# Windowed attention with residual, then normalized 3x3 convolution with residual, per image

A Trainium2 kernel in raw Bass, and a series of changes to it. Each change is traced through the code, then its result is given.

For each of two images the kernel runs 32 attention units of eight 8x8 windows and then 16 convolution strips of eight rows, with the image held in `img`. The attention loop is software-pipelined through the stages G, B, C, D and R over three rotating buffers, and the convolution alternates two buffers by `par`. The tensor engine does projections, scores, weighting and convolution in PSUM; the scalar and vector engines evacuate, normalize and exponentiate; Pool does setup, the `g_lo` subtraction and residual adds; the sync engine moves data. Order between engines comes from semaphores: `after` turns a unit number into a threshold, and the scalar engine first adds `AHEAD` units to every counted semaphore so that waits on units before the first are met.

## The inputs

The reference program's inputs, by name, type and shape:

~~~text
x: float32 [2, 128, 128, 128]
L0_conv_ac_w: float32 [128]
L0_conv_ac_b: float32 [128]
L0_conv_qkv_w: float32 [384, 128]
L0_conv_proj_w: float32 [128, 128]
L0_conv_proj_b: float32 [128]
L1_conv_W: float32 [128, 128, 3, 3]
L1_conv_bias: float32 [128, 1, 1]
~~~

## The kernel

This version passes the check below.

~~~python
from contextlib import ExitStack
import concourse.bass as bass
from concourse import mybir
F32 = mybir.dt.float32
F16 = mybir.dt.float16
ALU = mybir.AluOpType
ACT = mybir.ActivationFunctionType
AX = mybir.AxisListType
P = 128
BATCH = 2
C = 128
SIDE = 128
PIX = SIDE * SIDE
HEADS, HD, WS = 16, 8, 8
WIN = WS * WS
GROUPS, GC = 32, 4
EPS = 1e-5
UW = 8
UT = UW * WIN
UCOL = UW * WS
ACROSS = SIDE // UCOL
UNITS = PIX // UT
HG, HJ = 4, 4
PAIRS = UW // 2
PARTS = 3
ROWS = HJ * HD * PARTS
MROWS = 2 * HJ
HP = HEADS // 2
VC = 4 * HD
BUFS = 3
G_MAX = 6.0
PAIR_MAX = 4096.0
QKV_SCALE = PAIR_MAX / (G_MAX * C)
CONV_SCALE = 256.0
TINY = 1e-12
CROWS = 8
CUNITS = SIDE // CROWS
HALO = CROWS + 2
WIDE = SIDE + 2
TAPS = 9
CHUNK = 4
AHEAD = 4
def build(nc, x, ac_w, ac_b, qkv_w, proj_w, proj_b, conv_w, conv_b, out):
    stackd = nc.dram_tensor("stack_scratch", [BUFS, 2, P, PARTS, UT], F16, kind="Internal").ap()
    maxd = nc.dram_tensor("max_scratch", [BUFS, PAIRS * HEADS, 2, P], F16, kind="Internal").ap()
    ctx = ExitStack()
    with ctx:
        def sb(name, shape, dt=F32):
            return ctx.enter_context(nc.sbuf_tensor(name, shape, dt))
        img = sb("img", [P, SIDE, SIDE])
        q_stack = sb("q_stack", [P, BUFS, HG, UT], F16)
        k_stack = sb("k_stack", [P, BUFS, HG, HJ, UT], F16)
        v_ext = sb("v_ext", [P, BUFS, UW, HP, VC])
        g_hi = sb("g_hi", [P, BUFS, UW, 2, WIN], F16)
        g_lo = sb("g_lo", [P, BUFS, UW, 2, WIN], F16)
        w_hi = sb("w_hi", [P, 3, P], F16)
        w_lo = sb("w_lo", [P, 3, P], F16)
        pw = sb("pw", [P, 2, P])
        c_hi = sb("c_hi", [P, TAPS, P], F16)
        c_lo = sb("c_lo", [P, TAPS, P], F16)
        ident = sb("ident", [P, P])
        share = sb("share", [P, P])
        ones = sb("ones", [2, P])
        vecs = sb("vecs", [P, 4])
        st = sb("st", [P, UNITS, 6])
        sc = sb("sc", [P, 24])
        cf = sb("cf", [P, 12])
        am = sb("am", [P, 8])
        ws = sb("ws", [P, 8])
        m_all = sb("m_all", [P, 2, HG, PAIRS, HJ])
        tick = sb("tick", [P, 1])
        m_pair = sb("m_pair", [PAIRS * HEADS, 2, P], F16)
        work = sb("work", [P, 6912])
        def part(at, n):
            return work[:, at:at + n]
        qk = part(0, 1024).bitcast(F16).rearrange("p (s t) -> p s t", s=4)
        probs = part(1024, 2 * 512).rearrange("p (s t) -> p s t", s=2)
        aff = part(2048, 512)
        gpre = part(2560, 512)
        g32 = part(3072, 512)
        rden = part(3584, 512)
        rsh = part(4096, 512)
        o_n = part(4608, 1024).rearrange("p (w a q) -> p w a q", w=UW, a=2)
        res = part(5632, 512)
        n16 = HALO * WIDE
        cx_hi = [part(i * 652, 650).bitcast(F16).rearrange("p (r c) -> p r c", r=HALO) for i in range(2)]
        cx_lo = [part(1304 + i * 652, 650).bitcast(F16).rearrange("p (r c) -> p r c", r=HALO) for i in range(2)]
        cx32 = part(2608, HALO * SIDE).rearrange("p (r c) -> p r c", r=HALO)
        c_out = [part(4096 + i * 1024, 1024).rearrange("p (r c) -> p r c", r=CROWS) for i in range(2)]
        raw_qkv = part(0, 384).rearrange("p (t c) -> p t c", t=3)
        raw_proj = part(384, 256).rearrange("p (a c r) -> p a c r", a=2, c=4)
        raw_conv = part(640, C * TAPS).rearrange("p (i k) -> p i k", k=TAPS)
        ps = ctx.enter_context(nc.psum_tensor("ps", [P, 8, 512], F32))
        S_B, ST_B, PV_B, GA, GB = 0, 2, 4, 6, 7
        m4 = sb("m4", [P, HJ])
        names = {}
        def sem(name, per=1):
            s = ctx.enter_context(nc.semaphore(name))
            names[name] = (s, per)
            return s
        aff_done = sem("aff_done"); gpre_done = sem("gpre_done"); g32_done = sem("g32_done")
        g_hi_done = sem("g_hi_done", 2); g_lo_done = sem("g_lo_done", 2)
        q_done = sem("q_done"); k_done = sem("k_done"); v_done = sem("v_done", 2)
        q_hi_done = sem("q_hi_done"); q_lo_done = sem("q_lo_done")
        k_hi_done = sem("k_hi_done"); k_lo_done = sem("k_lo_done")
        v_even_done = sem("v_even_done", 2); v_odd_done = sem("v_odd_done", 2)
        qk_sent = sem("qk_sent", 32); stack_in = sem("stack_in", 80)
        s_done = sem("s_done", 8); max_done = sem("max_done", 8)
        mt_done = sem("mt_done"); m_hi_done = sem("m_hi_done"); m_lo_done = sem("m_lo_done")
        m_sent = sem("m_sent", 16); m_in = sem("m_in", 16)
        st_done = sem("st_done", 8); exp_done = sem("exp_done", 8); pv_done = sem("pv_done", 8)
        rden_done = sem("rden_done", 2); rsh_done = sem("rsh_done", 2); o_done = sem("o_done", 2)
        proj_done = sem("proj_done"); res_done = sem("res_done"); x1_done = sem("x1_done")
        bn_done = sem("bn_done")
        chi_done = sem("chi_done"); cx_done = sem("cx_done"); clo_done = sem("clo_done")
        conv_done = sem("conv_done", 2); cev_done = sem("cev_done", 2); cadd_done = sem("cadd_done")
        out_done = sem("out_done", 16); next_in = sem("next_in", 16); nbn_done = sem("nbn_done")
        settled = sem("settled")
        w_in = sem("w_in"); x_in = [sem(f"x_in{i}") for i in range(4)]
        pool_set = sem("pool_set"); pe_step = sem("pe_step"); act_step = sem("act_step")
        dve_step = sem("dve_step"); coef_ready = sem("coef_ready"); pads_zero = sem("pads_zero")
        aggr_done = sem("aggr_done"); gmean_done = sem("gmean_done"); dev_done = sem("dev_done")
        gvar_done = sem("gvar_done"); var_done = sem("var_done"); root_done = sem("root_done")
        amax_done = sem("amax_done"); diag_done = sem("diag_done"); scaled_done = sem("scaled_done")
        COUNTED = [n for n in names if n not in (
            "settled w_in x_in0 x_in1 x_in2 x_in3 pool_set pe_step act_step dve_step coef_ready pads_zero "
            "amax_done diag_done scaled_done aggr_done gmean_done dev_done gvar_done var_done root_done".split())]
        def after(eng, s, unit, k=None):
            name = next(n for n, (h, _) in names.items() if h is s)
            per = names[name][1]
            eng.wait_ge(s, unit * per + (AHEAD * per + (per if k is None else k)))
            if eng is nc.sync:
                eng.sem_inc(settled, 1)
        def pixels(u):
            return (u // ACROSS) * WS, (u % ACROSS) * UCOL
        block = ctx.enter_context(nc.Block())
        def iterations(eng, b, one):
            def active(i):
                return {s for s, lead in (("G", 3), ("B", 2), ("C", 1), ("D", 0), ("R", -1))
                        if 0 <= i + lead < UNITS}
            first, turns = 1, (UNITS - 4) // BUFS
            for i in range(-3, first):
                one(i, i % BUFS, active(i))
            with eng.Fori(0, turns) as t:
                for k in range(BUFS):
                    one(t * BUFS + (first + k), (first + k) % BUFS, active(first))
            for i in range(first + turns * BUFS, UNITS + 1):
                one(i, i % BUFS, active(i))
        def conv_units(eng, b, one):
            one(0, 0, True, False)
            with eng.Fori(0, (CUNITS - 4) // 2) as t:
                one(t * 2 + 1, 1, False, False)
                one(t * 2 + 2, 0, False, False)
            for t in range(CUNITS - 3, CUNITS):
                one(t, t % 2, False, t == CUNITS - 1)
        def key_major(row, by_window=False):
            if by_window:
                return row.rearrange("p (w k) -> p k w", w=UW)
            return row.rearrange("p (k w) -> p k w", w=UW)
        def peeled(i, k):
            return isinstance(i, int) and i == k
        def before_last(t):
            return 1 if peeled(t, CUNITS - 2) else 0
        def v_heads(bank, parity):
            rows = slice(64 * parity, 64 * parity + 64)
            return ps[rows, bank, :].rearrange("p (w h e d) -> p w h e d", w=4, e=2, d=HD)[:, :, :, parity, :]
        A_SLOPE, A_OFF, A_MEAN, C_SLOPE, C_OFF = 0, 1, 2, 3, 4
        S_QKV, S_CONV, R_QKV, R_CONV, R_EXP = 0, 1, 2, 3, 4
        @block.sync
        def _(sp):
            sp.wait_ge(pool_set, 1)
            sp.dma_start(raw_qkv, qkv_w.rearrange("(t d) c -> d t c", t=3)).then_inc(w_in, 16)
            for a in range(2):
                sp.dma_start(raw_proj[:, a, :, 0:2 * HD], proj_w[:, a * 64:(a + 1) * 64].rearrange("o (c r) -> o c r", r=16)).then_inc(w_in, 16)
            sp.dma_start(raw_conv, conv_w.rearrange("o i h w -> o i (h w)")).then_inc(w_in, 16)
            for i, v in enumerate((ac_w, ac_b, proj_b)):
                sp.dma_start(vecs[:, i:i + 1], v.rearrange("(c a) -> c a", a=1)).then_inc(w_in, 16)
            sp.dma_start(vecs[:, 3:4], conv_b.rearrange("c a b -> c (a b)")).then_inc(w_in, 16)
            for i in range(4):
                sp.dma_start(img[:, 32 * i:32 * i + 32, :], x[0, :, 32 * i:32 * i + 32, :]).then_inc(x_in[i], 16)
            for b in range(BATCH):
                def one(i, m, on):
                    n = i + b * UNITS
                    if "B" in on:
                        d, mb = n + 2, (m + 2) % BUFS
                        after(sp, stack_in, d - 1)
                        for s in (q_lo_done, q_hi_done, k_hi_done, k_lo_done):
                            after(sp, s, d)
                        both = stackd[mb].rearrange("a r s t -> r a s t")
                        sp.dma_start(both[:, :, 0:2, :], qk[:, :, :].rearrange("p (a s) t -> p a s t", s=2)).then_inc(qk_sent, 16)
                        sp.dma_start(both[:, :, 2, :], qk[:, 1:3, :]).then_inc(qk_sent, 16)
                        after(sp, qk_sent, d)
                        after(sp, st_done, d - BUFS)
                        sp.dma_start(q_stack[0:ROWS, mb, :, :],
                                     stackd[mb, 0].rearrange("(g r) s t -> (r s) g t", g=HG)).then_inc(stack_in, 16)
                        k_rows = stackd[mb, 1].rearrange("(g j d) s t -> j (d s) g t", g=HG, j=HJ)
                        for j in range(HJ):
                            n_r = HD * PARTS
                            sp.dma_start(k_stack[n_r * j:n_r * j + n_r, mb, :, j, :], k_rows[j]).then_inc(stack_in, 16)
                    if "C" in on:
                        d, mb = n + 1, (m + 1) % BUFS
                        after(sp, m_in, d - 1)
                        after(sp, m_hi_done, d)
                        after(sp, m_lo_done, d)
                        sp.dma_start(maxd[mb], m_pair[:, :, :]).then_inc(m_sent, 16)
                        after(sp, m_sent, d)
                        after(sp, st_done, d - BUFS)
                        sp.dma_start(q_stack[ROWS:ROWS + MROWS, mb, :, :].rearrange("r g (p t) -> r (g p) t", p=PAIRS),
                                     maxd[mb].rearrange("(a j) s t -> (j s) a t", j=HJ)).then_inc(m_in, 16)
                iterations(sp, b, one)
                def conv_one(t, par, top, bottom):
                    n = t + b * CUNITS
                    row = t * CROWS
                    after(sp, cadd_done, n)
                    after(sp, out_done, n - 1)
                    sp.dma_start(out[b, :, bass.ds(row, CROWS), :], c_out[par][:, :, :]).then_inc(out_done, 16)
                    if b + 1 < BATCH and not top:
                        after(sp, chi_done, n)
                        after(sp, cx_done, n)
                        after(sp, next_in, t - 2)
                        sp.dma_start(img[:, bass.ds(row - CROWS, CROWS), :],
                                     x[b + 1, :, bass.ds(row - CROWS, CROWS), :]).then_inc(next_in, 16)
                        if bottom:
                            after(sp, next_in, t - 1)
                            sp.dma_start(img[:, bass.ds(row, CROWS), :],
                                         x[b + 1, :, bass.ds(row, CROWS), :]).then_inc(next_in, 16)
                conv_units(sp, b, conv_one)
            after(sp, out_done, BATCH * CUNITS - 1)
        @block.gpsimd
        def _(pool):
            g = nc.gpsimd
            g.memset(raw_proj, 0.0).then_inc(pool_set, 1)
            pool.wait_ge(pool_set, 1)
            g.memset(ident[:, :], 0.0).then_inc(pool_set, 1)
            pool.wait_ge(pool_set, 2)
            g.memset(share[:, :], 1.0 / GC).then_inc(pool_set, 1)
            pool.wait_ge(pool_set, 3)
            g.memset(ones[:, :], 1.0).then_inc(pool_set, 1)
            pool.wait_ge(pool_set, 4)
            g.memset(m4[ROWS:P, :], -PAIR_MAX).then_inc(pool_set, 1)
            pool.wait_ge(pool_set, 5)
            g.memset(m_all[:, 1, :, :, :], 0.0).then_inc(pool_set, 1)
            pool.wait_ge(pool_set, 6)
            g.affine_select(out=ident[:, :], in_=ident[:, :], compare_op=ALU.not_equal, fill=1.0,
                            base=0, pattern=[[-1, P]], channel_multiplier=1).then_inc(pool_set, 1)
            pool.wait_ge(pool_set, 7)
            sv = share[:, :].rearrange("p (a c) -> p a c", c=GC)
            g.affine_select(out=sv, in_=sv, compare_op=ALU.is_ge, fill=0.0,
                            base=0, pattern=[[-GC, GROUPS], [0, GC]], channel_multiplier=1).then_inc(pool_set, 1)
            pool.wait_ge(pool_set, 8)
            mv = m4[ROWS:P, :]
            g.affine_select(out=mv, in_=mv, compare_op=ALU.is_ge, fill=0.0,
                            base=0, pattern=[[-2, HJ]], channel_multiplier=1).then_inc(pool_set, 1)
            pool.wait_ge(pool_set, 9)
            g.affine_select(out=sv, in_=sv, compare_op=ALU.is_ge, fill=0.0,
                            base=GC - 1, pattern=[[GC, GROUPS], [0, GC]], channel_multiplier=-1).then_inc(pool_set, 1)
            pool.wait_ge(pool_set, 10)
            g.affine_select(out=mv, in_=mv, compare_op=ALU.is_ge, fill=0.0,
                            base=1, pattern=[[2, HJ]], channel_multiplier=-1).then_inc(pool_set, 1)
            pool.wait_ge(pool_set, 11)
            g.memset(k_stack[:, :, :, :, :].bitcast(F32), 0.0).then_inc(pool_set, 1)
            pool.wait_ge(pool_set, 12)
            g.memset(v_ext[:, :, :, :, :], 0.0).then_inc(pool_set, 1)
            pool.wait_ge(pool_set, 13)
            ve = v_ext[:, :, :, :, :].rearrange("p m w h v -> p (m w h) v")
            g.memset(ve[0:64, :, 2 * HD:3 * HD], 1.0).then_inc(pool_set, 1)
            pool.wait_ge(pool_set, 14)
            g.memset(ve[64:P, :, 3 * HD:4 * HD], 1.0).then_inc(pool_set, 1)
            pool.wait_ge(pool_set, 15)
            for b in range(BATCH):
                def one(i, m, on):
                    n = i + b * UNITS
                    if "R" in on:
                        d = n - 1
                        row, col = pixels(i - 1)
                        here = img[:, bass.ds(row, WS), bass.ds(col, UCOL)]
                        after(pool, res_done, d)
                        g.tensor_tensor(here, here, res.rearrange("p (r c) -> p r c", r=WS), ALU.add).then_inc(x1_done, 1)
                    if "G" in on:
                        d, mb = n + 3, m % BUFS
                        after(pool, g_hi_done, d)
                        for e in range(2):
                            g.tensor_tensor(g_lo[:, mb, :, e, :], g32.rearrange("p (w q) -> p w q", w=UW),
                                            g_hi[:, mb, :, e, :], ALU.subtract).then_inc(g_lo_done, 1)
                iterations(pool, b, one)
                def conv_one(t, par, top, bottom):
                    n = t + b * CUNITS
                    after(pool, cev_done, n)
                    g.tensor_tensor(c_out[par][:, :, :], c_out[par][:, :, :],
                                    img[:, bass.ds(t * CROWS, CROWS), :], ALU.add).then_inc(cadd_done, 1)
                conv_units(pool, b, conv_one)
        @block.scalar
        def _(act):
            a = nc.scalar
            for n in COUNTED:
                s, per = names[n]
                act.sem_inc(s, AHEAD * per)
            def root(k):
                act.wait_ge(var_done, k + 1)
                a.activation(sc[:, 5:6], sc[:, 4:5], ACT.Sqrt).then_inc(root_done, 1)
            act.wait_ge(pe_step, 3)
            a.copy(w_hi[:, :, :], ps[:, 0, 0:3 * P].rearrange("p (t d) -> p t d", t=3)).then_inc(act_step, 1)
            act.wait_ge(pe_step, 4)
            a.copy(pw[:, :, :], ps[:, 1, 0:2 * P].rearrange("p (t d) -> p t d", t=2)).then_inc(act_step, 1)
            for j in range(3):
                k0, k1 = 4 * j, min(4 * j + 4, TAPS)
                act.wait_ge(pe_step, 5 + j)
                a.copy(c_hi[:, k0:k1, :], ps[:, 2 + j, 0:(k1 - k0) * P].rearrange("p (t d) -> p t d", t=k1 - k0)).then_inc(act_step, 1)
            for b in range(BATCH):
                root(2 * b)
                def one(i, m, on):
                    n = i + b * UNITS
                    def exps(w):
                        after(act, st_done, n, w + 1)
                        after(act, pv_done, n, w - 1)
                        a.activation(probs[:, w % 2, :], ps[:, ST_B + w % 2, :], ACT.Exp,
                                     scale=ws[:, R_EXP:R_EXP + 1]).then_inc(exp_done, 1)
                    if "B" in on:
                        after(act, q_done, n + 2)
                        after(act, qk_sent, n + 1)
                        a.copy(qk[:, 1, :], ps[:, GA, :]).then_inc(q_hi_done, 1)
                        after(act, k_done, n + 2)
                        a.copy(key_major(qk[:, 2, :]), key_major(ps[:, GB, :], True)).then_inc(k_hi_done, 1)
                    if "D" in on:
                        exps(0)
                    for h in range(2):
                        if "B" in on:
                            mb = (m + 2) % BUFS
                            after(act, v_done, n + 2, h + 1)
                            after(act, pv_done, n + 2 - BUFS)
                            a.copy(v_ext[0:64, mb, 4 * h:4 * h + 4, :, 0:HD],
                                   v_heads(GA + h, 0)).then_inc(v_even_done, 1)
                        if "D" in on:
                            exps(1 + h)
                    if "D" in on:
                        exps(3)
                    if "R" in on:
                        after(act, proj_done, n - 1)
                        after(act, x1_done, n - 2)
                        a.activation(res.rearrange("p (r w c) -> p w r c", r=WS, w=UW),
                                     ps[:, GB, :].rearrange("p (w r c) -> p w r c", r=WS, w=UW), ACT.Identity,
                                     scale=ws[:, R_QKV:R_QKV + 1], bias=vecs[:, 2:3]).then_inc(res_done, 1)
                    if "D" in on:
                        exps(4)
                    if "G" in on:
                        row, col = pixels(i + 3)
                        if peeled(i, -3):
                            act.wait_ge(coef_ready, 2 * b + 1)
                        after(act, gpre_done, n + 2)
                        a.activation(aff.rearrange("p (r c) -> p r c", r=WS), img[:, bass.ds(row, WS), bass.ds(col, UCOL)],
                                     ACT.Identity, scale=cf[:, A_SLOPE:A_SLOPE + 1], bias=cf[:, A_OFF:A_OFF + 1]).then_inc(aff_done, 1)
                    if "D" in on:
                        exps(5)
                    if "C" in on:
                        after(act, mt_done, n + 1)
                        after(act, m_sent, n)
                        a.mul(m_pair[:, 0, :], ps[0:PAIRS * HEADS, GA, 0:P], 1.0 / PAIR_MAX).then_inc(m_hi_done, 1)
                    if "D" in on:
                        exps(6)
                    if "G" in on:
                        after(act, g32_done, n + 3)
                        after(act, v_done, n)
                        for e in range(2):
                            a.copy(g_hi[:, m % BUFS, :, e, :], g32.rearrange("p (w q) -> p w q", w=UW)).then_inc(g_hi_done, 1)
                    if "D" in on:
                        exps(7)
                iterations(act, b, one)
                root(2 * b + 1)
                def conv_one(t, par, top, bottom):
                    n = t + b * CUNITS
                    def high(t, n, par, r0, r1):
                        after(act, conv_done, n - 2)
                        a.activation(cx_hi[par][:, r0:r1, 1:1 + SIDE], img[:, bass.ds(t * CROWS - 1 + r0, r1 - r0), :],
                                     ACT.Identity, scale=cf[:, C_SLOPE:C_SLOPE + 1], bias=cf[:, C_OFF:C_OFF + 1]).then_inc(chi_done, 1)
                    if top:
                        act.wait_ge(coef_ready, 2 * b + 2)
                        high(t, n, par, 1, HALO)
                    if not bottom:
                        high(t + 1, n + 1, 1 - par, 0, HALO - before_last(t))
                    for c in range(2):
                        after(act, conv_done, n, c + 1)
                        after(act, out_done, n - 2)
                        a.activation(c_out[par][:, CHUNK * c:CHUNK * c + CHUNK, :],
                                     ps[:, 2 * par + c, :].rearrange("p (r c) -> p r c", r=CHUNK), ACT.Identity,
                                     scale=ws[:, R_CONV:R_CONV + 1], bias=vecs[:, 3:4]).then_inc(cev_done, 1)
                conv_units(act, b, conv_one)
        @block.vector
        def _(dve):
            v = nc.vector
            chain = [0]
            def link(ins):
                chain[0] += 1
                ins.then_inc(dve_step, 1)
                dve.wait_ge(dve_step, chain[0])
            dve.wait_ge(w_in, 16 * 8)
            v.tensor_reduce(am[:, 0:1], raw_qkv, AX.XY, ALU.max, apply_absolute_value=True).then_inc(amax_done, 1)
            v.tensor_reduce(am[:, 1:2], raw_conv, AX.XY, ALU.max, apply_absolute_value=True).then_inc(amax_done, 1)
            dve.wait_ge(pe_step, 1)
            link(v.tensor_reduce(am[0:2, 2:3], ps[0:2, 0, 0:P], AX.X, ALU.max))
            dve.wait_ge(pool_set, 7)
            v.tensor_scalar(am[0:2, 4:6], ident[0:2, 0:2], am[0:2, 2:3], None, ALU.mult).then_inc(diag_done, 1)
            dve.wait_ge(pe_step, 2)
            link(v.tensor_scalar(am[:, 6:8], ps[:, 0, 0:2], TINY, None, ALU.max))
            link(v.reciprocal(ws[:, 6:8], am[:, 6:8]))
            for col, src, f in ((S_QKV, ws[:, 6:7], QKV_SCALE), (S_CONV, ws[:, 7:8], CONV_SCALE),
                                (R_QKV, am[:, 6:7], 1.0 / QKV_SCALE), (R_CONV, am[:, 7:8], 1.0 / CONV_SCALE)):
                link(v.tensor_scalar(ws[:, col:col + 1], src, f, None, ALU.mult))
            link(v.tensor_scalar(ws[:, 5:6], ws[:, R_QKV:R_QKV + 1], HD ** -0.5, None, ALU.mult))
            link(v.tensor_tensor(ws[:, R_EXP:R_EXP + 1], ws[:, 5:6], ws[:, R_QKV:R_QKV + 1], ALU.mult))
            v.tensor_scalar(raw_qkv, raw_qkv, ws[:, S_QKV:S_QKV + 1], None, ALU.mult).then_inc(scaled_done, 1)
            v.tensor_scalar(raw_conv, raw_conv, ws[:, S_CONV:S_CONV + 1], None, ALU.mult).then_inc(scaled_done, 1)
            flat = img[:, :, :].rearrange("p r c -> p (r c)")
            for i in range(UNITS):
                dve.wait_ge(x_in[i // 8], 16)
                last = v.bn_stats(st[:, i, :], flat[:, i * UT:(i + 1) * UT])
            link(last)
            def norm(k):
                mean, var, gm, dev, gv, root, r, t0, t1 = (sc[:, j:j + 1] for j in (0, 1, 2, 3, 4, 5, 6, 7, 8))
                if k:
                    dve.wait_ge(root_done, k)
                v.bn_aggr(sc[:, 0:2], st[:, :, :].rearrange("p u s -> p (u s)")).then_inc(aggr_done, 1)
                dve.wait_ge(gmean_done, k + 1)
                link(v.tensor_copy(gm, ps[:, GA, 0:1]))
                link(v.tensor_tensor(t0, mean, gm, ALU.subtract))
                link(v.tensor_tensor(t1, t0, t0, ALU.mult))
                v.tensor_tensor(dev, t1, var, ALU.add).then_inc(dev_done, 1)
                dve.wait_ge(gvar_done, k + 1)
                v.tensor_scalar(gv, ps[:, GA, 1:2], EPS, None, ALU.add).then_inc(var_done, 1)
                dve.wait_ge(root_done, k + 1)
                link(v.reciprocal(r, root))
                link(v.tensor_tensor(t0, r, r, ALU.mult))
                link(v.tensor_tensor(t1, t0, gv, ALU.mult))
                link(v.tensor_scalar(t0, t1, -0.5, 1.5, ALU.mult, ALU.add))
                link(v.tensor_tensor(t1, r, t0, ALU.mult))
                link(v.tensor_copy(r, t1))
                return gm, r, t0, t1
            for c in range(3):
                if c == 0:
                    dve.wait_ge(act_step, 1)
                    link(v.tensor_tensor(w_lo[:, :, :], ps[:, 0, 0:3 * P].rearrange("p (t d) -> p t d", t=3), w_hi[:, :, :], ALU.subtract))
                k0, k1 = 4 * c, min(4 * c + 4, TAPS)
                dve.wait_ge(act_step, 3 + c)
                link(v.tensor_tensor(c_lo[:, k0:k1, :], ps[:, 2 + c, 0:(k1 - k0) * P].rearrange("p (t d) -> p t d", t=k1 - k0),
                                     c_hi[:, k0:k1, :], ALU.subtract))
            dve.wait_ge(pool_set, 15)
            for j in range(HJ):
                rows = k_stack[ROWS:ROWS + MROWS, :, :, j, :].rearrange("p m g t -> p (m g) t")
                link(v.tensor_scalar(rows, rows, m4[ROWS:ROWS + MROWS, j:j + 1], None, ALU.add))
            for b in range(BATCH):
                gm, r, t0, t1 = norm(2 * b)
                link(v.tensor_tensor(t0, r, vecs[:, 0:1], ALU.mult))
                link(v.tensor_tensor(t1, t0, gm, ALU.mult))
                link(v.tensor_tensor(sc[:, 9:10], vecs[:, 1:2], t1, ALU.subtract))
                link(v.tensor_tensor(cf[:, A_SLOPE:A_SLOPE + 1], t0, r, ALU.mult))
                link(v.tensor_tensor(cf[:, A_OFF:A_OFF + 1], sc[:, 9:10], r, ALU.mult))
                v.tensor_copy(cf[:, A_MEAN:A_MEAN + 1], gm).then_inc(coef_ready, 1)
                dve.wait_ge(coef_ready, 2 * b + 1)
                def one(i, m, on):
                    n = i + b * UNITS
                    def divide(d, h):
                        after(dve, pv_done, d, 4 * h + 4)
                        after(dve, o_done, d, h)
                        v.reciprocal(rden, ps[:, PV_B + h, :]).then_inc(rden_done, 1)
                        after(dve, rden_done, d, h + 1)
                        v.memset(tick[:, :], 0.0)
                        v.stream_shuffle(rsh, rden, [16 + j % 16 for j in range(32)]).then_inc(rsh_done, 1)
                        after(dve, rsh_done, d, h + 1)
                        after(dve, proj_done, d - 1)
                        v.tensor_tensor(o_n[:, 4 * h:4 * h + 4, :, :],
                                        ps[:, PV_B + h, :].rearrange("p (w a q) -> p w a q", w=4, a=2),
                                        rsh.rearrange("p (w a q) -> p w a q", w=4, a=2), ALU.mult).then_inc(o_done, 1)
                    def row_max(p):
                        for h in range(2):
                            after(dve, s_done, n + 1, 2 * p + h + 1)
                            if p == 0 and h == 0:
                                after(dve, mt_done, n)
                            v.tensor_reduce(m_all[:, 0, 2 * h:2 * h + 2, p, :],
                                            ps[:, S_B + h, :].rearrange("p (g j k) -> p g j k", g=2, k=WIN), AX.X,
                                            ALU.max).then_inc(max_done, 1)
                    if peeled(i, 0) and b:
                        after(dve, out_done, b * CUNITS - 1)
                    if "R" in on:
                        divide(n - 1, 1)
                    if "B" in on:
                        after(dve, q_hi_done, n + 2)
                        v.tensor_tensor(qk[:, 0, :], ps[:, GA, :], qk[:, 1, :], ALU.subtract).then_inc(q_lo_done, 1)
                        after(dve, k_hi_done, n + 2)
                        v.tensor_tensor(key_major(qk[:, 3, :]), key_major(ps[:, GB, :], True), key_major(qk[:, 2, :]),
                                        ALU.subtract).then_inc(k_lo_done, 1)
                    for p in range(PAIRS):
                        if "C" in on:
                            row_max(p)
                        if "B" in on and p < 2:
                            after(dve, v_done, n + 2, p + 1)
                            after(dve, pv_done, n + 2 - BUFS)
                            v.tensor_copy(v_ext[64:P, (m + 2) % BUFS, 4 * p:4 * p + 4, :, HD:2 * HD],
                                          v_heads(GA + p, 1)).then_inc(v_odd_done, 1)
                    if "G" in on:
                        row, col = pixels(i + 3)
                        after(dve, aff_done, n + 3)
                        after(dve, g32_done, n + 2)
                        v.scalar_tensor_tensor(out=gpre.rearrange("p (r c) -> p r c", r=WS),
                                               in0=img[:, bass.ds(row, WS), bass.ds(col, UCOL)],
                                               scalar=cf[:, A_MEAN:A_MEAN + 1],
                                               in1=aff.rearrange("p (r c) -> p r c", r=WS),
                                               op0=ALU.subtract, op1=ALU.mult).then_inc(gpre_done, 1)
                        after(dve, gpre_done, n + 3)
                        after(dve, g_lo_done, n + 2)
                        v.tensor_scalar(g32.rearrange("p (w r c) -> p r w c", w=UW, r=WS),
                                        gpre.rearrange("p (r w c) -> p r w c", r=WS, w=UW),
                                        0.0, G_MAX, ALU.max, ALU.min).then_inc(g32_done, 1)
                    if "D" in on:
                        divide(n, 0)
                    if "C" in on:
                        after(dve, m_hi_done, n + 1)
                        v.scalar_tensor_tensor(out=m_pair[:, 1, :], in0=ps[0:PAIRS * HEADS, GA, 0:P], scalar=1.0 / PAIR_MAX,
                                               in1=m_pair[:, 0, :], op0=ALU.mult, op1=ALU.subtract).then_inc(m_lo_done, 1)
                    if "R" in on:
                        row, col = pixels(i - 1)
                        after(dve, x1_done, n - 1)
                        v.bn_stats(st[:, bass.ds(i - 1, 1), :].rearrange("p a s -> p (a s)"),
                                   img[:, bass.ds(row, WS), bass.ds(col, UCOL)]).then_inc(bn_done, 1)
                iterations(dve, b, one)
                after(dve, bn_done, (b + 1) * UNITS - 1)
                gm, r, t0, t1 = norm(2 * b + 1)
                link(v.tensor_copy(cf[:, C_SLOPE:C_SLOPE + 1], r))
                link(v.tensor_tensor(t0, gm, r, ALU.mult))
                v.tensor_scalar(cf[:, C_OFF:C_OFF + 1], t0, -1.0, None, ALU.mult).then_inc(coef_ready, 1)
                dve.wait_ge(coef_ready, 2 * b + 2)
                for buf in cx_hi + cx_lo:
                    v.memset(buf[:, :, 0:WIDE:WIDE - 1], 0.0).then_inc(pads_zero, 1)
                for buf in (cx_hi[0], cx_lo[0]):
                    v.memset(buf[:, 0, 1:1 + SIDE], 0.0).then_inc(pads_zero, 1)
                def conv_one(t, par, top, bottom):
                    n = t + b * CUNITS
                    def low(t, n, par, r0, r1):
                        rows = cx32[:, r0:r1, :]
                        after(dve, clo_done, n - 1)
                        v.tensor_scalar(rows, img[:, bass.ds(t * CROWS - 1 + r0, r1 - r0), :],
                                        cf[:, C_SLOPE:C_SLOPE + 1], cf[:, C_OFF:C_OFF + 1], ALU.mult, ALU.add).then_inc(cx_done, 1)
                        after(dve, cx_done, n)
                        after(dve, chi_done, n)
                        after(dve, conv_done, n - 2)
                        if r1 < HALO:
                            for buf in (cx_hi[par], cx_lo[par]):
                                v.memset(buf[:, HALO - 1, 1:1 + SIDE], 0.0).then_inc(pads_zero, 1)
                        v.tensor_tensor(cx_lo[par][:, r0:r1, 1:1 + SIDE], rows, cx_hi[par][:, r0:r1, 1:1 + SIDE],
                                        ALU.subtract).then_inc(clo_done, 1)
                    if top:
                        low(t, n, par, 1, HALO)
                    if not bottom:
                        low(t + 1, n + 1, 1 - par, 0, HALO - before_last(t))
                    if b + 1 < BATCH and not top:
                        strip_stats(t - 1)
                        if bottom:
                            strip_stats(t)
                def strip_stats(s):
                    after(dve, next_in, s)
                    for half in range(2):
                        last = v.bn_stats(st[:, bass.ds(s * 2 + half, 1), :].rearrange("p a s -> p (a s)"),
                                          img[:, bass.ds(s * CROWS + half * 4, 4), :])
                    last.then_inc(nbn_done, 1)
                conv_units(dve, b, conv_one)
                if b + 1 < BATCH:
                    after(dve, nbn_done, CUNITS - 1)
        @block.tensor
        def _(pe):
            t_ = nc.tensor
            pe.wait_ge(pool_set, 11)
            pe.wait_ge(amax_done, 2)
            t_.transpose(ps[0:2, 0, 0:P], am[:, 0:2], ident[:, :]).then_inc(pe_step, 1)
            pe.wait_ge(diag_done, 1)
            t_.matmul(ps[:, 0, 0:2], ones[:, :], am[0:2, 4:6], start=True, stop=True).then_inc(pe_step, 1)
            pe.wait_ge(scaled_done, 1)
            for k in range(3):
                mm = t_.transpose(ps[:, 0, k * P:(k + 1) * P], raw_qkv[:, k, :], ident[:, :])
            mm.then_inc(pe_step, 1)
            for k in range(2):
                mm = t_.transpose(ps[:, 1, k * P:(k + 1) * P], raw_proj[:, k, :, :].rearrange("p c r -> p (c r)"), ident[:, :])
            mm.then_inc(pe_step, 1)
            pe.wait_ge(scaled_done, 2)
            for k in range(TAPS):
                mm = t_.transpose(ps[:, 2 + k // 4, (k % 4) * P:(k % 4 + 1) * P], raw_conv[:, :, k], ident[:, :])
                if k % 4 == 3 or k == TAPS - 1:
                    mm.then_inc(pe_step, 1)
            def norm(k):
                pe.wait_ge(aggr_done, k + 1)
                t_.matmul(ps[:, GA, 0:1], share[:, :], sc[:, 0:1], start=True, stop=True).then_inc(gmean_done, 1)
                pe.wait_ge(dev_done, k + 1)
                t_.matmul(ps[:, GA, 1:2], share[:, :], sc[:, 3:4], start=True, stop=True).then_inc(gvar_done, 1)
            def three(o, lhs_hi, lhs_lo, rhs_hi, rhs_lo, first=True, last=True):
                t_.matmul(o, lhs_hi, rhs_hi, start=first, stop=False)
                t_.matmul(o, lhs_lo, rhs_hi, start=False, stop=False)
                return t_.matmul(o, lhs_hi, rhs_lo, start=False, stop=last)
            for b in range(BATCH):
                norm(2 * b)
                def one(i, m, on):
                    n = i + b * UNITS
                    def project(which, bank, event):
                        mb = (m + 2) % BUFS
                        three(ps[:, bank, :], w_hi[:, which, :], w_lo[:, which, :],
                              g_hi[:, mb, :, 0, :], g_lo[:, mb, :, 0, :]).then_inc(event, 1)
                    def v_rows(h):
                        mb = (m + 2) % BUFS
                        bank = GA + h
                        if h == 0:
                            after(pe, q_lo_done, n + 2)
                        else:
                            after(pe, k_lo_done, n + 2)
                        for w in range(4 * h, 4 * h + 4):
                            twice = [g[:, mb, w, :, :].rearrange("p e q -> p (e q)") for g in (g_hi, g_lo)]
                            o = ps[:, bank, (w % 4) * P:(w % 4 + 1) * P]
                            mm = three(o, twice[0], twice[1], w_hi[:, 2, :], w_lo[:, 2, :])
                        mm.then_inc(v_done, 1)
                    def keys(buf, rows, g, j0, j1, w):
                        return k_stack[rows, buf, g, j0:j1, :].rearrange("r j (k w) -> r (j k) w", w=UW)[:, :, w]
                    def scores(p):
                        mb = (m + 1) % BUFS
                        for h in range(2):
                            after(pe, max_done, n + 1, 2 * p + h - 1)
                            for gg in range(2):
                                for w in range(2):
                                    win = 2 * p + w
                                    tok = slice(win * WIN, (win + 1) * WIN)
                                    mm = t_.matmul(ps[64 * w:64 * w + 64, S_B + h, gg * 256:gg * 256 + 256],
                                                   q_stack[0:ROWS, mb, 2 * h + gg, tok],
                                                   keys(mb, slice(0, ROWS), 2 * h + gg, 0, HJ, win), start=True, stop=True)
                            mm.then_inc(s_done, 1)
                    def scores_t(w):
                        tok = slice(w * WIN, (w + 1) * WIN)
                        after(pe, exp_done, n, w - 1)
                        for hp in range(HP):
                            g, j = hp // 2, 2 * (hp % 2)
                            mm = t_.matmul(ps[:, ST_B + w % 2, hp * WIN:(hp + 1) * WIN],
                                           keys(m, slice(0, ROWS + MROWS), g, j, j + 2, w),
                                           q_stack[0:ROWS + MROWS, m, g, tok], start=True, stop=True)
                        mm.then_inc(st_done, 1)
                    def weigh(w):
                        after(pe, exp_done, n, w + 1)
                        if w % 4 == 0:
                            after(pe, o_done, n - 1, w // 4 + 1)
                        for hp in range(HP):
                            a, c = hp // 4, hp % 4
                            col = (w % 4) * P + a * WIN
                            mm = t_.matmul(ps[32 * c:32 * c + 32, PV_B + w // 4, col:col + WIN],
                                           v_ext[:, m, w, hp, :], probs[:, w % 2, hp * WIN:(hp + 1) * WIN],
                                           start=True, stop=True)
                        mm.then_inc(pv_done, 1)
                    def output(d):
                        after(pe, o_done, d)
                        for a in range(2):
                            mm = t_.matmul(ps[:, GB, :], pw[:, a, :], o_n[:, :, a, :], start=(a == 0), stop=(a == 1))
                        mm.then_inc(proj_done, 1)
                    if "B" in on:
                        after(pe, g_hi_done, n + 2)
                        after(pe, g_lo_done, n + 2)
                        after(pe, m_lo_done, n)
                        project(0, GA, q_done)
                        after(pe, res_done, n - 2)
                        project(1, GB, k_done)
                    for w in range(UW):
                        if "C" in on and w < PAIRS:
                            if w == 0:
                                after(pe, stack_in, n + 1)
                            scores(w)
                        if "D" in on:
                            if w == 0:
                                after(pe, m_in, n)
                            scores_t(w)
                            if w > 0:
                                weigh(w - 1)
                        if "B" in on and w < 2:
                            v_rows(w)
                        if "R" in on and w == 2:
                            if "B" in on:
                                after(pe, v_even_done, n + 2)
                                after(pe, v_odd_done, n + 2)
                            output(n - 1)
                        if "C" in on and w == 4:
                            after(pe, max_done, n + 1)
                            if "B" in on:
                                after(pe, v_even_done, n + 2, 1)
                                after(pe, v_odd_done, n + 2, 1)
                            t_.transpose(ps[:, GA, 0:P], m_all[:, :, :, :, :].rearrange("p e g a j -> p (e g a j)"),
                                         ident[:, :]).then_inc(mt_done, 1)
                    if "D" in on:
                        weigh(UW - 1)
                iterations(pe, b, one)
                norm(2 * b + 1)
                def conv_one(t, par, top, bottom):
                    n = t + b * CUNITS
                    after(pe, chi_done, n)
                    after(pe, clo_done, n)
                    if top:
                        pe.wait_ge(pads_zero, 8 * b + 6)
                    if bottom:
                        pe.wait_ge(pads_zero, 8 * b + 8)
                    for c in range(2):
                        after(pe, cev_done, n - 2, c + 1)
                        for k in range(TAPS):
                            rows = slice(CHUNK * c + k // 3, CHUNK * c + k // 3 + CHUNK)
                            cols = slice(k % 3, k % 3 + SIDE)
                            mm = three(ps[:, 2 * par + c, :], c_hi[:, k, :], c_lo[:, k, :],
                                       cx_hi[par][:, rows, cols], cx_lo[par][:, rows, cols],
                                       first=(k == 0), last=(k == TAPS - 1))
                        mm.then_inc(conv_done, 1)
                conv_units(pe, b, conv_one)
_INS = ["x", "L0_conv_ac_w", "L0_conv_ac_b", "L0_conv_qkv_w", "L0_conv_proj_w", "L0_conv_proj_b",
        "L1_conv_W", "L1_conv_bias"]
_OUT = ((2, 128, 128, 128), "float32")
def kernel(**inputs):
    import numpy as _np
    import concourse.bacc as _bacc
    from concourse import mybir as _mybir
    from concourse.bass_utils import run_bass_kernel_spmd as _run
    nc = _bacc.Bacc("TRN2", target_bir_lowering=False, num_devices=1)
    arrays, args = {}, []
    for name in _INS:
        a = _np.ascontiguousarray(inputs[name])
        arrays[f"in_{name}_dram"] = a
        args.append(nc.dram_tensor(f"in_{name}_dram", a.shape, _mybir.dt.from_np(a.dtype), kind="ExternalInput").ap())
    shape, dtype = _OUT
    args.append(nc.dram_tensor("out_0_dram", shape, _mybir.dt.from_np(_np.dtype(dtype)), kind="ExternalOutput").ap())
    build(nc, *args)
    r = _run(nc, [arrays], core_ids=[0])
    return r.results[0]["out_0_dram"]
~~~

## The check

Each version is built for the chip and then run in the instruction-level simulator with its race detector on. The run must end, and the outputs must be finite and agree with the reference within bounds. A version can fail by a data race (a PSUM bank conflict among them), a semaphore race, a deadlock, NaN or inf, wrong values, a read of memory that it has not written, or a refusal by the build. The simulator fills memory that was never written with NaN and refuses most reads of bytes that still belong to an earlier tile.

## Change 1, to the kernel above

~~~diff
--- before.py
+++ after.py
@@ -543,7 +543,7 @@
                         after(dve, conv_done, n - 2)
                         if r1 < HALO:
                             for buf in (cx_hi[par], cx_lo[par]):
-                                v.memset(buf[:, HALO - 1, 1:1 + SIDE], 0.0).then_inc(pads_zero, 1)
+                                v.memset(buf[:, HALO - 1, :], 0.0).then_inc(pads_zero, 1)
                         v.tensor_tensor(cx_lo[par][:, r0:r1, 1:1 + SIDE], rows, cx_hi[par][:, r0:r1, 1:1 + SIDE],
                                         ALU.subtract).then_inc(clo_done, 1)
                     if top:
~~~

The change widens the two `memset` calls that zero row `HALO - 1` of `cx_hi[par]` and `cx_lo[par]` from columns `1:1 + SIDE` to all `WIDE` columns. Two things are to be checked: whether the earlier `memset` of the pad columns is ordered before this second write of them, and whether every matmul that read those pad columns has finished once `conv_done` for `n - 2` is met.

Four calls `v.memset(buf[:, :, 0:WIDE:WIDE - 1], 0.0)` write the pad columns and two row-0 calls follow, which brings `pads_zero` to 8b + 6. The tensor engine passes `pe.wait_ge(pads_zero, 8 * b + 6)` in its top unit before any convolution matmul of that image. The widened call runs only where `r1 < HALO`, which is unit t = 15 with `par` = 1, and `after(dve, conv_done, n - 2)` stands in front of it. That wait needs unit 13's matmuls, which come behind the top unit's wait, so the first write of columns 0 and 129 is complete before the second.

Odd units use buffer 1, so unit 13 is its last reader before unit 15. For b = 0 the threshold is 13*2 + 8 + 2 = 36: 8 from the scalar engine and 28 from units 0 to 13. Each increment sits on a chunk's last matmul, and matmuls complete in program order, so the reads are over.

The scalar engine fills rows 0 to 8 there, never row 9. Unit 15's matmuls wait for `pads_zero` at 8b + 8, which counts both widened writes.

Verdict: it passes the check.

Result: the version passed the check.

## Change 2, to the kernel above

~~~diff
--- before.py
+++ after.py
@@ -212,7 +212,6 @@
                     n = t + b * CUNITS
                     row = t * CROWS
                     after(sp, cadd_done, n)
-                    after(sp, out_done, n - 1)
                     sp.dma_start(out[b, :, bass.ds(row, CROWS), :], c_out[par][:, :, :]).then_inc(out_done, 16)
                     if b + 1 < BATCH and not top:
                         after(sp, chi_done, n)
~~~

The change removes the sync engine's wait on `out_done` for unit `n - 1` before it issues the output DMA of unit `n`. Two things are to be checked: whether the scalar engine's wait on `out_done` for `n - 2` still proves that the DMA reading `c_out[par]` has finished, and whether `cadd_done` alone orders the new DMA after the last write of `c_out[par]`.

`out_done` counts 16 per unit and the scalar engine first adds 64, so `after(act, out_done, n - 2)` at n = 2 asks for 0*16 + 64 + 16 = 80. Unit 0's DMA reads `c_out[0]`, unit 1's reads `c_out[1]`, and unit 2 writes `c_out[0]` again. On sync the wait left before unit 1's DMA is `after(sp, cadd_done, n)`. That follows from `cev_done` for unit 1, where the scalar engine's `out_done` threshold is 64, met by its own increments. Both DMAs can therefore be in flight on one semaphore.

The page "DMA: Bandwidth & Descriptors" of the Trainium skill states that the SDMA engines post their increments independently, so a later DMA's early completions can fill an earlier one's count. The value 80 can be reached with increments from unit 1 while unit 0 is unfinished. The wait no longer identifies unit 0.

`cadd_done` comes from Pool's add, the last write of `c_out[par]` in its unit, so the second place holds, but it orders only the new DMA's start. The scalar engine's wait is a semaphore race, and its `activation` can overwrite `c_out[0]` during the read.

Verdict: it fails with a semaphore race.

Result: the version failed with a semaphore race.

~~~text
SemaphoreRace: Activation (I-2029) waits for semaphore $139 out_done >= 80, which can be met by SP (I-416) (incremented it to 80) and also by SP (I-436) (incremented it to 96): on hardware the wait may pass after either.
~~~

## Change 3, to the kernel above

~~~diff
--- before.py
+++ after.py
@@ -254,12 +254,9 @@
             pool.wait_ge(pool_set, 9)
             g.affine_select(out=sv, in_=sv, compare_op=ALU.is_ge, fill=0.0,
                             base=GC - 1, pattern=[[GC, GROUPS], [0, GC]], channel_multiplier=-1).then_inc(pool_set, 1)
-            pool.wait_ge(pool_set, 10)
             g.affine_select(out=mv, in_=mv, compare_op=ALU.is_ge, fill=0.0,
                             base=1, pattern=[[2, HJ]], channel_multiplier=-1).then_inc(pool_set, 1)
-            pool.wait_ge(pool_set, 11)
             g.memset(k_stack[:, :, :, :, :].bitcast(F32), 0.0).then_inc(pool_set, 1)
-            pool.wait_ge(pool_set, 12)
             g.memset(v_ext[:, :, :, :, :], 0.0).then_inc(pool_set, 1)
             pool.wait_ge(pool_set, 13)
             ve = v_ext[:, :, :, :, :].rearrange("p m w h v -> p (m w h) v")
~~~

The change removes the Pool engine's waits on `pool_set` at 10, 11 and 12, so two `affine_select` calls and the `memset` calls of `k_stack` and `v_ext` issue without waits between them. Two things are to be checked: whether those four instructions touch disjoint bytes, and whether the tensor engine's wait on `pool_set` at 11 is met only by the increments it was written for.

The four instructions write `share`, `m4`, `k_stack` and `v_ext`, four separate `sb` tensors, so their bytes are disjoint. They are the tenth to thirteenth increments of `pool_set`. Each Q7 core runs its instructions in order and an instruction completes when all eight cores are done, so the eleventh increment is the second `m4` select's and `pe.wait_ge(pool_set, 11)` keeps its meaning. Both places hold.

The break is in which core serves which partitions. The second select on `share` covers 128 partitions, and core 6 reads 96-111. The select on `mv` starts at `ROWS` = 96, and shares are counted from there, so core 0 reads 96-111. With `pool.wait_ge(pool_set, 10)` gone, core 0 finishes its share of `share` and starts `m4` while core 6 still reads `share` on those partitions. Two cores read the same sixteen partitions at once, which is the data race.

A second fault follows: the `k_stack` `memset` spans all partitions, so core 6 can write 96-111 while core 0 still writes `m4`. It is met later because that `memset` is issued after the `m4` select.

Verdict: it fails with a data race.

Result: the version failed with a data race.

~~~text
RaceCondition: Serialization hazard (Pool instruction with Q7 core 6 reading SBUF partitions 96-111 then Pool instruction with Q7 core 0 reading SBUF partitions 96-111): the earlier instruction is Pool instruction #15 and engine Pool is only synchronized with Pool instructions through #14 when the current instruction issues; two Q7 cores both reading, or both writing, the same 16 SBUF partitions at the same time can corrupt data and hang the Pool engine (seen on trn2 hardware). Make the Pool engine wait for the earlier instruction's completion before it issues the current one.
Earlier instruction:
[cut]
~~~

## Change 4, to the kernel above

~~~diff
--- before.py
+++ after.py
@@ -243,7 +243,6 @@
             pool.wait_ge(pool_set, 6)
             g.affine_select(out=ident[:, :], in_=ident[:, :], compare_op=ALU.not_equal, fill=1.0,
                             base=0, pattern=[[-1, P]], channel_multiplier=1).then_inc(pool_set, 1)
-            pool.wait_ge(pool_set, 7)
             sv = share[:, :].rearrange("p (a c) -> p a c", c=GC)
             g.affine_select(out=sv, in_=sv, compare_op=ALU.is_ge, fill=0.0,
                             base=0, pattern=[[-GC, GROUPS], [0, GC]], channel_multiplier=1).then_inc(pool_set, 1)
~~~

The change removes the Pool engine's wait on `pool_set` at 7, between the `affine_select` on `ident` and the first one on `share`. Two things are to be checked: whether the vector engine's wait on `pool_set` at 7 still proves that `ident` is complete, and whether the `affine_select` on `share` depends on nothing that the `ident` instruction writes.

The select on `ident` is the seventh increment of `pool_set` and the first select on `share` the eighth; `pool.wait_ge(pool_set, 6)` stands before both. Each Q7 core starts an instruction only after its own share of the one before, and an instruction completes when all eight cores are done. The `share` select therefore cannot complete before the `ident` select, and the seventh increment belongs to `ident`. `dve.wait_ge(pool_set, 7)` before the read of `ident[0:2, 0:2]` still proves the identity complete, and the tensor engine waits for 11.

The `share` select reads and writes only `sv`, a view of `share`, whose earlier writer is the third Pool instruction, the `memset` to 1.0 / `GC`. The wait at 6 covers it. No byte of `ident` appears.

The pair also keeps the cores apart. Both selects span 128 partitions from partition 0, so core k serves partitions 16k to 16k + 15 in each, and no two cores meet on one group. The next instruction, on `mv` from partition 96, stands behind `pool.wait_ge(pool_set, 8)`, which requires both selects complete.

Verdict: it passes the check.

Result: the version passed the check.

## Change 5, to the kernel above

~~~diff
--- before.py
+++ after.py
@@ -212,7 +212,6 @@
                     n = t + b * CUNITS
                     row = t * CROWS
                     after(sp, cadd_done, n)
-                    after(sp, out_done, n - 1)
                     sp.dma_start(out[b, :, bass.ds(row, CROWS), :], c_out[par][:, :, :]).then_inc(out_done, 16)
                     if b + 1 < BATCH and not top:
                         after(sp, chi_done, n)
@@ -530,7 +529,7 @@
                 for buf in cx_hi + cx_lo:
                     v.memset(buf[:, :, 0:WIDE:WIDE - 1], 0.0).then_inc(pads_zero, 1)
                 for buf in (cx_hi[0], cx_lo[0]):
-                    v.memset(buf[:, 0, 1:1 + SIDE], 0.0).then_inc(pads_zero, 1)
+                    v.memset(buf[:, 0, :], 0.0).then_inc(pads_zero, 1)
                 def conv_one(t, par, top, bottom):
                     n = t + b * CUNITS
                     def low(t, n, par, r0, r1):
~~~

The change removes the sync engine's `out_done` wait for `n - 1` before the output DMA, and widens the `memset` of row 0 in `cx_hi[0]` and `cx_lo[0]` to all columns. Two things are to be checked: whether the row `memset` is ordered after the pad-column `memset` of the same bytes, and whether `out_done` for `n - 2` still proves `c_out[par]` free.

The pad call `v.memset(buf[:, :, 0:WIDE:WIDE - 1], 0.0)` writes columns 0 and 129 of all ten rows, in `cx_hi[0]` first. Three more pad calls follow, then `v.memset(buf[:, 0, :], 0.0)`, which now writes columns 0 to 129 of row 0 in `cx_hi[0]`. The last vector wait, `dve.wait_ge(coef_ready, 2 * b + 2)`, stands before the first pad call, and `pads_zero` is waited on only by the tensor engine. Two writes of the same bytes of `work` have no wait between them, which is a data race. Both store zero, so a chip would hold zero either way; here the race detector's rule alone is broken.

At n = 2 the scalar engine's `out_done` threshold is 0*16 + 64 + 16 = 80. Unit 1's output DMA can now be in flight with unit 0's, and increments of either can make up 80, so `c_out[0]` is not proven free: a second fault. It is met later, because that wait stands behind `conv_done` for unit 2, and the tensor engine's top unit waits for `pads_zero` at 6, all six `memset` calls.

Verdict: it fails with a data race.

Result: the version failed with a data race.

~~~text
RaceCondition: Single-core race (core 0)
WRITE(work) without proper synchronization with prior op WRITE(work) which is DVE instruction #856, but this WRITE is only synchronized with DVE instructions through #855.
Prior Instruction I-3635 : DVE Memset wait:S[coef_ready]>=2 out=[dt.float16@work_set:[[13824, 128], [130, 10], [129, 2]]] mode=Const constant=0  update:S[pads_zero]++1
Current Instruction I-3639 : DVE Memset out=[dt.uint32@work_set:[[6912, 128], [1, 65]]] mode=Const constant=0  update:S[pads_zero]++1
~~~
